# A change to a kernel

A Trainium2 kernel in raw Bass. Each change is traced through the code before it is run; then its result is given, and at the end why.

## The inputs

The reference program's inputs, by name, type and shape:

~~~text
L0_attn_x: float32 [16, 256, 128]
L0_attn_Wq: float32 [128, 1024]
L0_attn_bq: float32 [1024]
L0_attn_Wk: float32 [128, 1024]
L0_attn_bk: float32 [1024]
L0_attn_Wv: float32 [128, 1024]
L0_attn_bv: float32 [1024]
L0_attn_Wo: float32 [1024, 128]
L0_ffn_router_w: float32 [8, 128]
L0_ffn_router_b: float32 [8]
L0_ffn_gate_w: float32 [8, 512, 128]
L0_ffn_up_w: float32 [8, 512, 128]
L0_ffn_down_w: float32 [8, 128, 512]
L1_attn_w_dk: float32 [128, 128]
L1_attn_b_dk: float32 [128]
L1_attn_w_dv: float32 [128, 128]
L1_attn_b_dv: float32 [128]
L1_attn_w_uk: float32 [128, 128]
L1_attn_b_uk: float32 [128]
L1_attn_w_uv: float32 [128, 128]
L1_attn_b_uv: float32 [128]
L1_attn_w_o: float32 [128, 128]
L1_attn_b_o: float32 [128]
L1_ffn_router_w: float32 [128, 8]
L1_ffn_router_b: float32 [8]
L1_ffn_w1: float32 [8, 128, 256]
L1_ffn_b1: float32 [8, 256]
L1_ffn_w2: float32 [8, 256, 128]
L1_ffn_b2: float32 [8, 128]
L1_ffn_sw1: float32 [2, 128, 256]
L1_ffn_sb1: float32 [2, 256]
L1_ffn_sw2: float32 [2, 256, 128]
L1_ffn_sb2: float32 [2, 128]
~~~

## The kernel

This version passes the check below. Parts that the changes do not touch are left out, as marked.

~~~python
from contextlib import ExitStack
import concourse.bass as bass
from concourse import mybir
F32 = mybir.dt.float32
F32R = mybir.dt.float32r
BF16 = mybir.dt.bfloat16
I32 = mybir.dt.int32
U32 = mybir.dt.uint32
ALU = mybir.AluOpType
ACT = mybir.ActivationFunctionType
AX = mybir.AxisListType
P = 128
B, T = 16, 256
NT = B * T
QB = T // P
# ... lines 16 to 22 left out
HP = H0 // 2
# ... lines 24 to 26 left out
H1, DH1 = 16, 8
# ... lines 28 to 47 left out
        self.eng, self.sem, self.base, self.per, self.k, self.i = eng, sem, 0, 0, 0, None
    def loop(self, i, per, first=0):
# ... lines 50 to 52 left out
    def end(self, count):
        assert self.k == self.per, (self.k, self.per)
        self.base, self.k, self.i = self.base + self.per * count, 0, None
# ... lines 56 to 71 left out
def attention0(nc, ctx, g, d):
    sb = lambda name, shape, dt=F32: ctx.enter_context(nc.sbuf_tensor("a0_" + name, shape, dt))
    g.sems = []
    def sem(name):
        g.sems.append(nc.alloc_semaphore("a0_" + name))
        return g.sems[-1]
# ... lines 78 to 83 left out
    bias = sb("bias", [P, 3, HP])
# ... lines 85 to 99 left out
    ot = sb("ot", [P, HP, T])
# ... lines 101 to 122 left out
    before = sb("before", [P, P], F32R)
    stage = sb("stage", [P, 2, W0C // 2])
    S = g.psum[:, 0:4, :]
# ... lines 126 to 131 left out
    qk_ps, qk_done, v_ps, v_done = sem("qk_ps"), sem("qk_done"), sem("v_ps"), sem("v_done")
    sc_ps, nmx_done, exp_done, prob_done = sem("sc_ps"), sem("nmx_done"), sem("exp_done"), sem("prob_done")
    pt_ps, pt_done, pv_ps, ot_done = sem("pt_ps"), sem("pt_done"), sem("pv_ps"), sem("ot_done")
    y_ps, res_done, xres_done = sem("y_ps"), sem("res_done"), sem("xres_done")
    var_done, rstd_done, nrm_done = sem("var_done"), sem("rstd_done"), sem("nrm_done")
    ntr_ps, nt_act, nt_done = sem("ntr_ps"), sem("nt_act"), sem("nt_done")
# ... lines 138 to 140 left out
    lg_ps, lg_done, oh_done, cum_done, rank_ps, rk_done, idx_done = (sem(n) for n in (
        "lg_ps", "lg_done", "oh_done", "cum_done", "rank_ps", "rk_done", "idx_done"))
# ... lines 143 to 363 left out
            def maxima(slot, n):
                dve.wait_ge(sc_ps, n)
                nc.vector.reduce_max(nmx[:, slot, 0, :], S[:, 2 * slot:2 * slot + 2, 0:P], AX.X, negate=True)
                nc.vector.reduce_max(nmx[:, slot, 1, :], S[:, 2 * slot:2 * slot + 2, P:SW], AX.X, negate=True).then_inc(nmx_done, 1)
# ... lines 368 to 418 left out
            def slots(n):
                dve.wait_ge(rk_done, n)
                chain.done(nc.vector.tensor_tensor(ohr[:], oh[:].bitcast(F32), rk[:], ALU.mult))
                chain.done(nc.vector.reduce_sum(slot[:], ohr[:], AX.X))
                nc.vector.tensor_copy(idx[:], slot[:]).then_inc(idx_done, 1)
# ... lines 424 to 508 left out
            def router(n):
                for q in range(QB):
                    out, at = QK[:, q * E0:(q + 1) * E0], slice(q * P, (q + 1) * P)
                    last = split_mm(nc, out, xr_h[:, at], xr_l[:, at], rw_h[:], rw_l[:], True, True)
                last.then_inc(lg_ps, 1)
# ... lines 514 to 594 left out
def routed0(nc, ctx, g, d):
    sb = lambda name, shape, dt=F32: ctx.enter_context(nc.sbuf_tensor("m0_" + name, shape, dt))
    sem = lambda name: ctx.enter_context(nc.semaphore("m0_" + name))
# ... lines 598 to 810 left out
def routed1(nc, ctx, g, d):
    sb = lambda name, shape, dt=F32: ctx.enter_context(nc.sbuf_tensor("m1_" + name, shape, dt))
    sem = lambda name: ctx.enter_context(nc.semaphore("m1_" + name))
# ... lines 814 to 831 left out
    with nc.Block() as block:
# ... lines 833 to 851 left out
        def _(pe):
            w = {}
            bias = g.q_stk[:, 0].rearrange("p h t -> p (h t)")
# ... lines 855 to 898 left out
        def _(act):
# ... lines 900 to 903 left out
            def turned(j):
# ... lines 905 to 935 left out
def attention1(nc, ctx, g, d):
    sb = lambda name, shape, dt=F32: ctx.enter_context(nc.sbuf_tensor("a1_" + name, shape, dt))
    g.sems = []
    def sem(name):
        g.sems.append(nc.alloc_semaphore("a1_" + name))
        return g.sems[-1]
    SCALE = DH1 ** -0.5
    HG = 4
    NGR = H1 // HG
    NPR = H1 // 2
# ... lines 946 to 948 left out
    sel = sb("sel", [P, 4, NGR, P], F32R)
    pick = sb("pick", [P, H1], F32R)
    warm = sb("warm", [P, HG])
    small32 = sb("small32", [P, 3, P])
# ... lines 953 to 955 left out
    wu = sb("wu", [P, 3, P])
# ... lines 957 to 963 stand in the diff
    qk_h, qk_l = sb("qk_h", [P, 2, T], F32R), sb("qk_l", [P, 2, T], F32R)
    q_stk = g.q_stk
    k_stk = sb("k_stk", [P, 2, NGR, T], F32R)
    in_head = sb("in_head", [P, HG])
    v = sb("v", [P, 2, QB, H1, VW])
# ... lines 969 to 975 stand in the diff
    ot = sb("ot", [P, T])
# ... lines 977 to 997 left out
    before32, before = sb("before32", [P, P]), sb("before", [P, P], F32R)
# ... lines 999 to 1013 left out
    done, at_start = sb("done", [P, TB, E1]), sb("at_start", [P, TB])
# ... lines 1015 to 1024 stand in the diff
        "stack_ps", "stack_act", "stack_dve", "s1_ps", "mx_done", "nmx_done", "mt_ps", "mt_done"))
    st_ps, exp_done, pv_ps, osb_done = (sem(n) for n in ("st_ps", "exp_done", "pv_ps", "osb_done"))
    o_ps, o_done, ot_ps, ot_done, y_ps, rt_done, rows_ps, var_done, rstd_done, nrm_done, ntr_ps, nt_act, nt_done = (
        sem(n) for n in ("o_ps", "o_done", "ot_ps", "ot_done", "y_ps", "rt_done", "rows_ps", "var_done", "rstd_done",
                         "nrm_done", "ntr_ps", "nt_act", "nt_done"))
    stage_in, w_in = sem("stage_in"), sem("w_in")
    y_in, filled = [sem("y_in0"), sem("y_in1")], sem("filled")
    th_done, pr_done, yw_done, res_done, cvar_done, crstd_done, rows_done, rtr_ps, rt_act, rx_done = (sem(n) for n in (
        "th_done", "pr_done", "yw_done", "res_done", "cvar_done", "crstd_done", "rows_done", "rtr_ps", "rt_act", "rx_done"))
    lg_ps, lg_done, lt_ps, lt_done, oh_done, cum_done, rank_ps, rk_done, idx_done = (sem(n) for n in (
# ... lines 1035 to 1046 left out
    def columns_of(n):
        return bass.ds(n * T + PAD, T)
    def within(n):
        return not isinstance(n, int) or n < B
    with nc.Block() as block:
        @block.sync
        def _(sp):
# ... lines 1054 to 1060 left out
            sp.dma_start(prob[:].rearrange("p a h t -> p (a h t)")[:, 0:H1 * P], d["sel"]).then_inc(sel_in, 16)
            def rows_of(m, p):
                rows = g.yt[bass.ds(m * (2 * T), 2 * T)] if not isinstance(m, int) else g.yt[m * 2 * T:(m + 1) * 2 * T]
                sp.dma_start(yin[:, p], rows.rearrange("(q p k) f -> p q k f", p=P, k=2)).then_inc(y_in[p], 16)
            def clear(c):
                for e in range(E1):
# ... lines 1067 to 1078 stand in the diff
            rows_of(1, 1)
            sp.dma_start(g.xs[IDLE:XROWS].rearrange("(p r) f -> p (r f)", p=P), d["fill_idle"]).then_inc(filled, 16)
            clear(0)
# ... lines 1082 to 1090 stand in the diff
                if a:
                    sp.wait_ge(biases, a)
# ... lines 1093 to 1096 left out
        def _(pe):
            def latents(at, n):
                for j in range(2):
                    last = split_mm(nc, MISC[:, j * T:(j + 1) * T], wd_h[:, j, :], wd_l[:, j, :], g.xth[:, at],
                                    g.xtl[:, at], True, True)
# ... lines 1102 to 1138 stand in the diff
                    last = nc.tensor.transpose(R0[0:2 * H1, q * P:(q + 1) * P], mh[:, q, :].bitcast(F32), g.ident[:])
                last.then_inc(mt_ps, 1)
            def scores(t, p):
# ... lines 1142 to 1148 stand in the diff
                last.then_inc(st_ps, 1)
            def outputs(k, p, n):
                pe.wait_ge(exp_done, n * NPR + 2 * k + 2)
                pe.wait_ge(osb_done, n * NGR + k + 1)
# ... lines 1153 to 1159 left out
            def tail_heads(n):
                pe.wait_ge(osb_done, n * NGR - (NGR - 1))
                for q in range(QB):
# ... lines 1163 to 1172 stand in the diff
                out = MISC[:, 0:T]
                nc.tensor.matmul(out, wu[:, 2, :], ot[:], start=True, stop=False)
                nc.tensor.matmul(out, ident_r[:], g.xth[:, at], start=False, stop=False)
                nc.tensor.matmul(out, ident_r[:], g.xtl[:, at], start=False, stop=True).then_inc(y_ps, 1)
# ... lines 1177 to 1180 left out
            def tail_store(p, n):
                pe.wait_ge(nrm_done, n)
                for q in range(QB):
                    last = nc.tensor.transpose(MISC[:, q * P:(q + 1) * P], nrm[:, p, q, 0:P], g.ident[:])
                last.then_inc(ntr_ps, 1)
            def incoming(n):
                pe.wait_ge(rows_done, n)
                for q in range(QB):
                    last = nc.tensor.transpose(MISC[:, q * P:(q + 1) * P], rows[:, q, :], g.ident[:])
                last.then_inc(rtr_ps, 1)
            def router(at, bank):
                split_mm(nc, bank[0:E1, 0:T], rw_h[:], rw_l[:], g.xth[:, at], g.xtl[:, at], True, True).then_inc(lg_ps, 1)
# ... lines 1193 to 1196 left out
            def ranks(n, bank):
                pe.wait_ge(cum_done, n)
                out = bank[:, 0:QB * 2 * E1]
                nc.tensor.matmul(out, before[:], oh[:].rearrange("p g e -> p (g e)"), start=True, stop=False)
                nc.tensor.matmul(out, g.ones[:], g.cum[:, 0:QB * 2, :].rearrange("p g e -> p (g e)"), start=False, stop=True
                                 ).then_inc(rank_ps, 1)
# ... lines 1203 to 1293 stand in the diff
                e, f = w // FB1, w % FB1
# ... lines 1295 to 1307 left out
            def expert_rows(n):
# ... lines 1309 to 1311 left out
                for b in range(GB):
                    last = nc.tensor.transpose(R1[:, b * P:(b + 1) * P], yt[:, n % 2, b * P:(b + 1) * P], g.ident[:])
                last.then_inc(er_ps, 1)
            pe.wait_ge(exp_done, B * NPR - 1)
            up(0)
            up(1)
# ... lines 1318 to 1324 stand in the diff
                    pe.wait_ge(nt_done, B + 1)
# ... lines 1326 to 1350 left out
                if k == 17:
                    pe.wait_ge(lt_done, B)
                    ranks(B, R0)
                if k == 20:
                    pe.wait_ge(rk_done, B)
                    nc.tensor.matmul(R0[:, 0:E1], g.ones[:], g.cum[:, QB * 2, :], start=True, stop=True).then_inc(count_ps, 1)
# ... lines 1357 to 1375 stand in the diff
                nc.scalar.activation(prob[:, k % 2, 2 * (t % 2):2 * (t % 2) + 2, :], ST[:, 2 * (t % 2):2 * (t % 2) + 2, :],
                                     ACT.Exp, scale=SCALE).then_inc(exp_done, 1)
# ... lines 1378 to 1386 stand in the diff
            def tail_store(at, n):
                act.wait_ge(ntr_ps, n)
                nc.scalar.activation(g.xth[:, at], MISC[:, 0:T], ACT.Copy).then_inc(nt_act, 1)
            def incoming(at, n):
                act.wait_ge(rtr_ps, n)
                nc.scalar.activation(g.xth[:, at], MISC[:, 0:T], ACT.Copy).then_inc(rt_act, 1)
            def router(n, bank):
                act.wait_ge(lg_ps, n)
                nc.scalar.activation(lgt[:], bank[0:E1, 0:T], ACT.Identity, bias=rb[0:E1, :]).then_inc(lg_done, 1)
            nc.scalar.activation(th[:], g.gap[:], ACT.Tanh, scale=0.5).then_inc(th_done, 1)
            act.wait_ge(loaded, LOADS * 16)
            act.wait_ge(consts, 2)
# ... lines 1399 to 1440 stand in the diff
                act.wait_ge(up_ps, k + 1)
# ... lines 1442 to 1444 left out
                nc.scalar.activation(hid[:, w, :], UP[k % AHEAD], ACT.Gelu, bias=b1[:, u:u + 1]).then_inc(act_done, 1)
# ... lines 1446 to 1448 left out
                nc.scalar.activation(hid_h[:, w, :], hid[:, w, :], ACT.Copy).then_inc(hi_done, 1)
            def expert_mean(n):
                act.wait_ge(down_ps, n * W + W)
                if n >= 2:
                    act.wait_ge(er_ps, n - 1)
# ... lines 1454 to 1460 stand in the diff
                if k + AHEAD < KS:
# ... lines 1462 to 1473 left out
        def _(pool):
            def rotate_x(at, n, count):
# ... lines 1476 to 1481 left out
            def rotate_k(n):
                pool.wait_ge(k_done, n)
                if not isinstance(n, int) or n > 1:
                    pool.wait_ge(k_split, n - 1)
                nc.gpsimd.tensor_tensor(kcos[:], k32[:], cos[:], ALU.mult).then_inc(kcos_done, 1)
# ... lines 1487 to 1489 left out
            def weigh_rows(m, p, turn):
# ... lines 1491 to 1502 left out
            def incoming_power(n):
                pool.wait_ge(cvar_done, n)
                nc.gpsimd.tensor_tensor(crstd[:], cveps[:], halfs[:], ALU.pow).then_inc(crstd_done, 1)
# ... lines 1506 to 1541 left out
            weigh_rows(0, 0, 16)
            incoming_power(1)
            weigh_rows(1, 1, 16)
            pool.wait_ge(rx_done, 1)
# ... lines 1546 to 1578 stand in the diff
            power(B + 1)
# ... lines 1580 to 1589 left out
        def _(dve):
# ... lines 1591 to 1600 left out
            def rotate_q_first(n):
                dve.wait_ge(k_done, n)
                rotate_first(MISC[:, T:2 * T], xsin, xsin_done)
            def rotate_q_rest(n):
                rotate_rest(0, xsin, xcos, rq, (xsin_done, xcos_done, q_split), n)
            def values(p, n):
                dve.wait_ge(v_ps, n)
# ... lines 1608 to 1613 stand in the diff
                dve.wait_ge(stack_ps, n * NGR + (k + 1 - NGR))
# ... lines 1615 to 1634 stand in the diff
                for q in range(QB):
# ... lines 1636 to 1642 left out
            def variances(n):
# ... lines 1644 to 1651 left out
            def normalise(p, n):
# ... lines 1653 to 1657 left out
            def incoming_variances(n):
# ... lines 1659 to 1666 left out
            def incoming_rows(n):
# ... lines 1668 to 1672 left out
            def incoming_low(at, n):
                dve.wait_ge(rt_act, n)
                nc.vector.tensor_tensor(g.xtl[:, at], MISC[:, 0:T], g.xth[:, at].bitcast(F32), ALU.subtract).then_inc(rx_done, 1)
# ... lines 1676 to 1678 left out
            def route(p, n):
# ... lines 1680 to 1693 left out
            def slots(n, bank):
# ... lines 1695 to 1700 left out
            def tail_store(at, n):
                dve.wait_ge(nt_act, n)
                nc.vector.tensor_tensor(g.xtl[:, at], MISC[:, 0:T], g.xth[:, at].bitcast(F32), ALU.subtract
                                        ).then_inc(nt_done, 1)
# ... lines 1705 to 1722 left out
            nc.vector.tensor_tensor(wd_l[:], small32[:, 0:2, :], wd_h[:].bitcast(F32), ALU.subtract).then_inc(consts, 1)
            dve.wait_ge(sel_in, 16)
            nc.vector.tensor_copy(sel[:].rearrange("p a k n -> p (a k n)"),
                                  prob[:].rearrange("p a h t -> p (a h t)")[:, 0:H1 * P]).then_inc(sel_done, 1)
            incoming_variances(1)
            incoming_rows(1)
# ... lines 1729 to 1784 stand in the diff
                dve.wait_ge(hi_done, k + 1)
                nc.vector.tensor_tensor(hid_l[:, w, :], hid[:, w, :], hid_h[:, w, :].bitcast(F32), ALU.subtract
                                        ).then_inc(hid_done, 1)
            def add_experts(n):
# ... lines 1789 to 1791 left out
                nc.vector.tensor_tensor(g.x1[:, at], g.x1[:, at], R1, ALU.add).then_inc(added, 1)
# ... lines 1793 to 1866 left out
def final1(nc, ctx, g, d):
    sb = lambda name, shape, dt=F32: ctx.enter_context(nc.sbuf_tensor("f1_" + name, shape, dt))
    sem = lambda name: ctx.enter_context(nc.semaphore("f1_" + name))
# ... lines 1870 to 1881 left out
    with nc.Block() as block:
# ... lines 1883 to 1907 left out
        def _(act):
            nc.scalar.activation(th[:], g.gap[:], ACT.Tanh, scale=0.5).then_inc(th_done, 1)
            for n in range(NG):
# ... lines 1911 to 1913 left out
                for b in range(GB):
                    last = nc.scalar.activation(out[:, n % 2, b, :], res[:, n % 2, b, :], ACT.Identity,
                                                scale=rstd[:, n % 2, b:b + 1], bias=shift[:, n % 2, b:b + 1])
# ... lines 1917 to 1978 left out
    turn = np.zeros((P, P), np.float32)
    half = DH1 // 2
# ... lines 1981 to 1989 left out
    sel = np.zeros((P, 4, H1 // 4, P), np.float32)
# ... lines 1991 to 2026 left out
        g.psum = ctx.enter_context(nc.psum_tensor("psum", [P, 8, 512], F32))
        g.spare = keep("spare", [P, 1])
        g.ident = keep("ident", [P, P])
# ... lines 2030 to 2049 left out
        g.q_stk = keep("q_stk", [P, 2, H1, T], F32R)
# ... lines 2051 to 2073 left out
~~~

## The check

Each version is built for the chip and then run in the instruction-level simulator with its race detector on. The run must end, and the outputs must be finite and agree with the reference within bounds. A version can fail by a data race, a semaphore race, a deadlock, NaN or inf, wrong values, a read of memory that it has not written, or a refusal by the build. The simulator fills memory that was never written with NaN and refuses most reads of bytes that still belong to an earlier tile. The race detector takes semaphore waits and drains, with what follows from them, as order. Queue order serves between TensorE's matmuls and transposes, except in the row-tile case below; on another engine it does not order a compute instruction's write after an earlier compute instruction's read, whatever the distance. It also counts as data races, when nothing orders them, two engines on one PSUM bank and 32-partition quadrant, reads included; two matmuls from different row tiles of one tiling mode into one bank and quadrant; and two Pool instructions in which different Q7 cores both read or both write the same 16 partitions, the cores being counted from each operand's start partition. A wait on an engine's compute instruction covers its earlier compute instructions. Most reads of SBUF or PSUM bytes last written under another tensor's name are refused, padding included.

## Change 1, to the kernel above

~~~diff
--- before.py
+++ after.py
@@ -957,7 +957,7 @@
     bias = sb("bias", [P, 4])
     buv = sb("buv", [P, P])
     cos, sin = sb("cos", [P, T]), sb("sin", [P, T])
-    lat = sb("lat", [P, 2, T])
+    klat, vlat = sb("klat", [P, T]), sb("vlat", [P, 2, T])
     k32, x32 = sb("k32", [P, T]), sb("x32", [P, T])
     xcos, kcos, xsin, ksin = (sb(n, [P, T]) for n in ("xcos", "kcos", "xsin", "ksin"))
     rq, rk = sb("rq", [P, T]), sb("rk", [P, T])
@@ -969,7 +969,7 @@
     mx = sb("mx", [P, QB, H1])
     mh = sb("mh", [P, QB, 2 * H1], F32R)
     nmx = sb("nmx", [P, QB, H1])
-    mt = sb("mt", [P, T], F32R)
+    mt = sb("mt", [P, 2, T], F32R)
     osb = sb("osb", [P, NGR, T])
     rs = sb("rs", [P, QB, H1])
     o = sb("o", [P, QB, P])
@@ -1015,10 +1015,11 @@
     idle, row = sb("idle", [P, TB]), sb("row", [P, TB])
     ST = g.psum[:, 0:4, :]
     R0, R1, PV, MISC = (g.psum[:, k, :] for k in (4, 5, 6, 7))
+    IN_R1 = (4, 9, 13, 15)
     loaded, consts, dve_chain, pool_chain = sem("loaded"), sem("consts"), sem("dve_chain"), sem("pool_chain")
     sel_in, sel_done = sem("sel_in"), sem("sel_done")
-    lat_ps, lat_done, k_ps, k_done, v_ps, v_done = (sem(n) for n in (
-        "lat_ps", "lat_done", "k_ps", "k_done", "v_ps", "v_done"))
+    lat_ps, lat_done, k_ps, k_done, v_ps, v_done, turn_ps = (sem(n) for n in (
+        "lat_ps", "lat_done", "k_ps", "k_done", "v_ps", "v_done", "turn_ps"))
     xsin_done, ksin_done, xcos_done, kcos_done, q_split, k_split = (sem(n) for n in (
         "xsin_done", "ksin_done", "xcos_done", "kcos_done", "q_split", "k_split"))
     stack_ps, stack_act, stack_dve, s1_ps, mx_done, nmx_done, mt_ps, mt_done = (sem(n) for n in (
@@ -1067,12 +1068,12 @@
                     at = c * GT + e * STRIDE
                     rows = g.xs[bass.ds(at, GT)] if not isinstance(c, int) else g.xs[at:at + GT]
                     sp.dma_start(rows.rearrange("(p r) f -> p (r f)", p=P), d["fill"][e]).then_inc(filled, 16)
-            def loads(j, last=False):
+            def loads(j):
                 for half in range(2):
                     n = j * 2 + half
-                    if not last:
-                        sp.wait_ge(yw_done, n + 1)
-                        rows_of(n + 2, half)
+                    if within(n + 4):
+                        sp.wait_ge(yw_done, n + 3)
+                        rows_of(n + 4, half)
                 sp.wait_ge(filled, j * (E1 * 16) + (E1 + 1) * 16)
                 clear(j + 1)
             rows_of(0, 0)
@@ -1082,9 +1083,13 @@
             sp.dma_start(stage, d["w1"][:, E1 * W1C:]).then_inc(stage_in, 16)
             for e in range(E1):
                 sp.dma_start(g.w[:, e * W1C:(e + 1) * W1C], d["w1"][:, e * W1C:(e + 1) * W1C]).then_inc(w_in, 16)
-            with sp.Fori(0, B // 2 - 1) as j:
+            for m in (2, 3):
+                sp.wait_ge(yw_done, m - 1)
+                rows_of(m, m % 2)
+            with sp.Fori(0, B // 2 - 2) as j:
                 loads(j)
-            loads(B // 2 - 1, True)
+            for j in (B // 2 - 2, B // 2 - 1):
+                loads(j)
             sp.wait_ge(w_in, E1 * 16)
             sp.wait_ge(pv_ps, B * NGR)
             for a in range(2):
@@ -1102,37 +1107,35 @@
                 last.then_inc(lat_ps, 1)
             def keys(at, n):
                 pe.wait_ge(lat_done, n)
-                nc.tensor.matmul(MISC[:, 0:T], wu[:, 0, :], lat[:, 0, :], start=True, stop=True)
+                nc.tensor.matmul(MISC[:, 0:T], wu[:, 0, :], klat[:], start=True, stop=True)
                 nc.tensor.matmul(MISC[:, T:2 * T], rot[:], g.xth[:, at], start=True, stop=False)
                 nc.tensor.matmul(MISC[:, T:2 * T], rot[:], g.xtl[:, at], start=False, stop=True).then_inc(k_ps, 1)
-            def values(n):
-                pe.wait_ge(k_done, n)
-                pe.wait_ge(xsin_done, n)
-                for q in range(QB):
-                    nc.tensor.matmul(MISC[:, q * P:(q + 1) * P], lat[:, 1, q * P:(q + 1) * P], wu[:, 1, :],
-                                     start=True, stop=True)
-                nc.tensor.matmul(MISC[:, T:2 * T], small32[:, 2, :], k32[:], start=True, stop=True).then_inc(v_ps, 1)
-            def stacks(groups, n):
-                pe.wait_ge(q_split, n)
-                pe.wait_ge(k_split, n)
-                for k in groups:
-                    if k >= 2:
-                        pe.wait_ge((stack_act, stack_dve)[k % 2], n * 2 - 1)
-                    for j in range(2):
-                        out = (R0, R1)[k % 2][:, j * T:(j + 1) * T]
-                        nc.tensor.matmul(out, sel[:, 2 * j, k, :], qk_h[:, j, :], start=True, stop=False)
-                        last = nc.tensor.matmul(out, sel[:, 2 * j + 1, k, :], qk_l[:, j, :], start=False, stop=True)
-                    last.then_inc(stack_ps, 1)
-            def first_scores(h, p, n):
-                if h == 0:
-                    pe.wait_ge(stack_act, n * 2)
-                    pe.wait_ge(stack_dve, n * 2)
-                if h >= 2:
-                    pe.wait_ge(mx_done, n * H1 + (h - 1 - H1))
-                for q in range(QB):
-                    last = nc.tensor.matmul((R0, R1)[h % 2][:, q * T:(q + 1) * T], q_stk[:, p, h, q * P:(q + 1) * P],
+            def values(p):
+                for q in range(QB):
+                    last = nc.tensor.matmul(MISC[:, q * P:(q + 1) * P], vlat[:, p, q * P:(q + 1) * P], wu[:, 1, :],
+                                            start=True, stop=True)
+                last.then_inc(v_ps, 1)
+            def turn():
+                nc.tensor.matmul(MISC[:, T:2 * T], small32[:, 2, :], k32[:], start=True, stop=True).then_inc(turn_ps, 1)
+            def stack(k, bank):
+                for j in range(2):
+                    out = bank[:, j * T:(j + 1) * T]
+                    nc.tensor.matmul(out, sel[:, 2 * j, k, :], qk_h[:, j, :], start=True, stop=False)
+                    last = nc.tensor.matmul(out, sel[:, 2 * j + 1, k, :], qk_l[:, j, :], start=False, stop=True)
+                last.then_inc(stack_ps, 1)
+            def first_scores(h, p, bank):
+                for q in range(QB):
+                    last = nc.tensor.matmul(bank[:, q * T:(q + 1) * T], q_stk[:, p, h, q * P:(q + 1) * P],
                                             k_stk[:, p, h // HG, :], start=True, stop=True)
                 last.then_inc(s1_ps, 1)
+            def heads(p, n, *wanted):
+                for h in wanted:
+                    if h % HG == 0:
+                        pe.wait_ge((stack_act, stack_dve)[h // HG % 2], n * 2 - 1 + h // (2 * HG))
+                    before = [b for b in range(h) if (b in IN_R1) == (h in IN_R1)]
+                    if before:
+                        pe.wait_ge(mx_done, n * H1 - H1 + before[-1] + 1)
+                    first_scores(h, p, R1 if h in IN_R1 else R0)
             def maxima(n):
                 pe.wait_ge(nmx_done, n)
                 for q in range(QB):
@@ -1142,7 +1145,7 @@
                 for h in (2 * t, 2 * t + 1):
                     out = ST[:, 2 * (t % 2) + h % 2, :]
                     nc.tensor.matmul(out.rearrange("p (k q) -> p k q", k=QB), pick[:, h:h + 1].to_broadcast([P, P]),
-                                     mt[:].unsqueeze(1).to_broadcast([P, QB, T]), start=True, stop=False)
+                                     mt[:, p].unsqueeze(1).to_broadcast([P, QB, T]), start=True, stop=False)
                     for k in range(QB):
                         last = nc.tensor.matmul(out[:, k * T:(k + 1) * T], k_stk[:, p, h // HG, k * P:(k + 1) * P], q_stk[:, p, h, :],
                                                 start=False, stop=k == QB - 1)
@@ -1163,10 +1166,10 @@
                     for k in range(NGR):
                         last = nc.tensor.transpose((R0, R1)[q][:, k * P:(k + 1) * P], osb[:, k, q * P:(q + 1) * P], g.ident[:])
                 last.then_inc(o_ps, 1)
-            def tail_columns(n):
+            def tail_columns(n, bank):
                 pe.wait_ge(o_done, n)
                 for q in range(QB):
-                    last = nc.tensor.transpose(R0[:, q * P:(q + 1) * P], o[:, q, :], g.ident[:])
+                    last = nc.tensor.transpose(bank[:, q * P:(q + 1) * P], o[:, q, :], g.ident[:])
                 last.then_inc(ot_ps, 1)
             def tail_project(at, n):
                 pe.wait_ge(ot_done, n)
@@ -1203,91 +1206,157 @@
             pe.wait_ge(loaded, LOADS * 16)
             pe.wait_ge(consts, 2)
             pe.wait_ge(init, 1)
-            at = columns_of(0)
             incoming(1)
             pe.wait_ge(rx_done, 1)
-            latents(at, 1)
-            keys(at, 1)
-            values(1)
+            latents(columns_of(0), 1)
+            keys(columns_of(0), 1)
+            pe.wait_ge(k_done, 1)
+            pe.wait_ge(xsin_done, 1)
+            values(0)
+            turn()
             pe.wait_ge(sel_done, 1)
-            stacks(range(NGR), 1)
-            for h in range(H1):
-                first_scores(h, 0, 1)
+            pe.wait_ge(q_split, 1)
+            pe.wait_ge(k_split, 1)
+            stack(0, R0)
+            stack(1, R1)
+            pe.wait_ge(stack_act, 1)
+            stack(2, R0)
+            pe.wait_ge(stack_dve, 1)
+            stack(3, R1)
             pe.wait_ge(v_done, 1)
             pe.wait_ge(ksin_done, 1)
             incoming(2)
-            pe.wait_ge(rx_done, 2)
-            latents(columns_of(1), 2)
-            keys(columns_of(1), 2)
+            pe.wait_ge(stack_act, 2)
+            pe.wait_ge(stack_dve, 2)
+            for h in range(H1):
+                if h >= 2:
+                    pe.wait_ge(mx_done, h - 1)
+                first_scores(h, 0, (R0, R1)[h % 2])
+                if h == 3:
+                    pe.wait_ge(rx_done, 2)
+                    latents(columns_of(1), 2)
+                if h == 7:
+                    keys(columns_of(1), 2)
+            pe.wait_ge(k_done, 2)
+            pe.wait_ge(xsin_done, 2)
+            turn()
             maxima(1)
+            pe.wait_ge(q_split, 2)
+            pe.wait_ge(k_split, 2)
+            stack(0, R1)
+            pe.wait_ge(stack_act, 3)
+            stack(1, R1)
+            pe.wait_ge(stack_dve, 3)
+            stack(2, R1)
+            pe.wait_ge(ksin_done, 2)
+            incoming(3)
+            pe.wait_ge(rx_done, 3)
+            latents(columns_of(2), 3)
+            keys(columns_of(2), 3)
+            pe.wait_ge(stack_act, 4)
             def batches(i, routed):
                 for p in range(2):
                     n = i * 2 + p
-                    ahead, behind = columns_of(n + 2), columns_of(n - 1)
+                    second, turned, fresh = within(n + 1), within(n + 2), within(n + 3)
+                    first = lambda *wanted: heads(1 - p, n + 2, *wanted) if second else None
                     for t in range(NPR):
                         if t == 0:
-                            if within(n + 1):
-                                values(n + 2)
+                            if second:
+                                pe.wait_ge(mx_done, n * H1 + H1)
+                                stack(3, R1)
                             pe.wait_ge(mt_done, n + 1)
                             pe.wait_ge(v_done, n + 1)
                         if t >= 2:
                             pe.wait_ge(exp_done, n * NPR + t - 1)
-                        if t >= 5 and within(n + 1):
-                            for h in range(4 * t - 16, 4 * t - 14):
-                                first_scores(h, 1 - p, n + 2)
                         scores(t, p)
-                        if t == 2:
-                            if within(n + 1):
-                                pe.wait_ge(v_done, n + 2)
-                                pe.wait_ge(ksin_done, n + 2)
-                            tail_project(behind, n + 1)
-                            if within(n + 1):
-                                stacks((0, 1), n + 2)
-                        if t == 4:
-                            outputs(1, p, n)
-                        if t == 7 and within(n + 2):
-                            pe.wait_ge(rx_done, n + 3)
-                            latents(ahead, n + 3)
-                        if t >= 4 and within(n + 1):
-                            for h in range(4 * t - (16 if t == 4 else 14), 4 * t - 12):
-                                first_scores(h, 1 - p, n + 2)
-                        if t == 6 and within(n + 2):
-                            pe.wait_ge(nt_done, n + 1)
-                            incoming(n + 3)
-                        if t == 2 and routed:
-                            pe.wait_ge(lt_done, n - 1)
-                        if t == 6 and routed:
-                            pe.wait_ge(rk_done, n - 1)
-                        if t in (2, 6):
-                            outputs(t // 2 - 1, p, n)
                         if t == 0:
+                            first(0)
+                            if turned:
+                                pe.wait_ge(k_done, n + 3)
+                                pe.wait_ge(xsin_done, n + 3)
+                            elif second:
+                                pe.wait_ge(nt_done, n)
+                            if second:
+                                values(1 - p)
+                            if turned:
+                                turn()
+                        if t == 1:
+                            first(1)
+                            if second:
+                                pe.wait_ge(mx_done, n * H1 + H1 + 2)
+                                pe.wait_ge(stack_dve, n * 2 + 4)
                             tail_heads(n + 1)
                             if routed:
                                 router(columns_of(n - 2), PV)
-                        if t == 1:
+                        if t == 2:
                             if routed:
                                 pe.wait_ge(lg_done, n - 1)
-                            tail_columns(n + 1)
+                            tail_columns(n + 1, R1)
                             if routed:
                                 router_rows(n - 1, PV)
+                            first(2)
                         if t == 3:
-                            if within(n + 1):
-                                stacks((2, 3), n + 2)
+                            first(3)
+                            if routed:
+                                pe.wait_ge(lt_done, n - 1)
+                            outputs(0, p, n)
+                            if second:
+                                pe.wait_ge(v_done, n + 2)
+                            if turned:
+                                pe.wait_ge(ksin_done, n + 3)
+                            tail_project(columns_of(n - 1), n + 1)
+                            first(4)
+                            if turned:
+                                pe.wait_ge(q_split, n + 3)
+                                pe.wait_ge(k_split, n + 3)
+                                pe.wait_ge(mx_done, n * H1 + H1 + 5)
+                                stack(0, R1)
+                        if t == 4:
                             pe.wait_ge(rt_done, n + 1)
                             tail_rows(n + 1)
+                            first(5)
+                            if routed:
+                                pe.wait_ge(osb_done, n * NGR + 2)
+                                ranks(n - 1, PV)
                         if t == 5:
+                            if routed:
+                                pe.wait_ge(rk_done, n - 1)
+                            outputs(1, p, n)
+                            first(6)
+                            if turned:
+                                pe.wait_ge(stack_act, n * 2 + 5)
+                                stack(1, R1)
+                            first(7)
+                        if t == 6:
                             tail_store(1 - p, n + 1)
-                            if routed:
-                                pe.wait_ge(osb_done, n * NGR + 3)
-                                ranks(n - 1, PV)
-                    if within(n + 2):
-                        keys(ahead, n + 3)
+                            first(8)
+                            if turned:
+                                pe.wait_ge(stack_dve, n * 2 + 5)
+                            first(9, 10)
+                            if turned:
+                                pe.wait_ge(mx_done, n * H1 + H1 + 10)
+                                stack(2, R1)
+                        if t == 7:
+                            outputs(2, p, n)
+                            if fresh:
+                                pe.wait_ge(nt_done, n + 1)
+                                incoming(n + 4)
+                            first(11, 12)
+                            if fresh:
+                                pe.wait_ge(rx_done, n + 4)
+                                latents(columns_of(n + 3), n + 4)
+                            if turned:
+                                pe.wait_ge(stack_act, n * 2 + 6)
+                            first(13, 14, 15)
+                    if fresh:
+                        keys(columns_of(n + 3), n + 4)
                     outputs(NGR - 1, p, n)
-                    if within(n + 1):
+                    if second:
                         maxima(n + 2)
             batches(0, False)
-            with pe.Fori(1, B // 2 - 1) as i:
+            with pe.Fori(1, B // 2 - 2) as i:
                 batches(i, True)
+            batches(B // 2 - 2, True)
             batches(B // 2 - 1, True)
             def up(k):
                 n, w = k // W, k % W
@@ -1318,7 +1387,7 @@
             pe.wait_ge(exp_done, B * NPR)
             up(2)
             tail_heads(B + 1)
-            tail_columns(B + 1)
+            tail_columns(B + 1, R0)
             for k in range(KS):
                 down(k)
                 if k + AHEAD == (NG - 1) * W:
@@ -1357,19 +1426,18 @@
             expert_rows(NG - 1)
         @block.scalar
         def _(act):
-            def latents(n):
+            def latents(p, n):
                 act.wait_ge(lat_ps, n)
-                for j in range(2):
-                    last = nc.scalar.activation(lat[:, j, :], MISC[:, j * T:(j + 1) * T], ACT.Identity, bias=bias[:, j:j + 1])
-                last.then_inc(lat_done, 1)
+                nc.scalar.activation(klat[:], MISC[:, 0:T], ACT.Identity, bias=bias[:, 0:1])
+                nc.scalar.activation(vlat[:, p, :], MISC[:, T:2 * T], ACT.Identity, bias=bias[:, 1:2]).then_inc(lat_done, 1)
             def keys(n):
                 act.wait_ge(k_ps, n)
                 nc.scalar.activation(k32[:], MISC[:, 0:T], ACT.Identity, bias=bias[:, 2:3]).then_inc(k_done, 1)
-            def stacks(k, p, n):
+            def stacks(k, p, bank, n):
                 act.wait_ge(stack_ps, n * NGR + (k + 1 - NGR))
                 for j in range(HG):
-                    nc.scalar.activation(q_stk[:, p, k * HG + j, :], R0[:, 0:T], ACT.Identity, scale=in_head[:, j:j + 1])
-                nc.scalar.activation(k_stk[:, p, k, :], R0[:, T:2 * T], ACT.Copy).then_inc(stack_act, 1)
+                    nc.scalar.activation(q_stk[:, p, k * HG + j, :], bank[:, 0:T], ACT.Identity, scale=in_head[:, j:j + 1])
+                nc.scalar.activation(k_stk[:, p, k, :], bank[:, T:2 * T], ACT.Copy).then_inc(stack_act, 1)
             def exps(t, n):
                 act.wait_ge(st_ps, n * NPR + t + 1)
                 k = t // 2
@@ -1378,9 +1446,9 @@
             def outputs(k, n):
                 act.wait_ge(pv_ps, n * NGR + k + 1)
                 nc.scalar.activation(osb[:, k, :], PV[:, (k % 2) * T:(k % 2 + 1) * T], ACT.Copy).then_inc(osb_done, 1)
-            def tail_columns(n):
+            def tail_columns(n, bank):
                 act.wait_ge(ot_ps, n)
-                nc.scalar.activation(ot[:], R0[:, 0:T], ACT.Copy).then_inc(ot_done, 1)
+                nc.scalar.activation(ot[:], bank[:, 0:T], ACT.Copy).then_inc(ot_done, 1)
             def tail_residual(n):
                 act.wait_ge(y_ps, n)
                 nc.scalar.activation(rt[:], MISC[:, 0:T], ACT.Identity, bias=bias[:, 3:4]).then_inc(rt_done, 1)
@@ -1399,42 +1467,48 @@
             act.wait_ge(init, 1)
             nc.scalar.activation(warm[:], bias[:], ACT.Exp)
             incoming(columns_of(0), 1)
-            latents(1)
+            latents(0, 1)
             keys(1)
-            stacks(0, 0, 1)
-            stacks(2, 0, 1)
+            stacks(0, 0, R0, 1)
+            stacks(2, 0, R0, 1)
             incoming(columns_of(1), 2)
-            latents(2)
+            latents(1, 2)
             keys(2)
+            stacks(0, 1, R1, 2)
+            stacks(2, 1, R1, 2)
+            incoming(columns_of(2), 3)
+            latents(0, 3)
+            keys(3)
             def batches(i, routed):
                 for p in range(2):
                     n = i * 2 + p
                     for t in range(NPR):
                         exps(t, n)
-                        if t == 1:
-                            tail_columns(n + 1)
+                        if t == 1 and routed:
+                            router(n - 1, PV)
                         if t == 2:
+                            tail_columns(n + 1, R1)
+                        if t == 3:
+                            outputs(0, n)
                             tail_residual(n + 1)
-                            if within(n + 1):
-                                stacks(0, 1 - p, n + 2)
-                        if t == 6 and within(n + 2):
-                            incoming(columns_of(n + 2), n + 3)
-                        if t in (2, 4, 6):
-                            outputs(t // 2 - 1, n)
-                        if t == 3 and within(n + 1):
-                            stacks(2, 1 - p, n + 2)
-                        if t == 0 and routed:
-                            router(n - 1, PV)
+                            if within(n + 2):
+                                stacks(0, p, R1, n + 3)
                         if t == 5:
+                            outputs(1, n)
+                        if t == 6:
                             tail_store(columns_of(n - 1), n + 1)
-                        if t == 7 and within(n + 2):
-                            latents(n + 3)
-                    if within(n + 2):
-                        keys(n + 3)
+                            if within(n + 2):
+                                stacks(2, p, R1, n + 3)
+                    outputs(2, n)
+                    if within(n + 3):
+                        incoming(columns_of(n + 3), n + 4)
+                        latents(1 - p, n + 4)
+                        keys(n + 4)
                     outputs(NGR - 1, n)
             batches(0, False)
-            with act.Fori(1, B // 2 - 1) as i:
+            with act.Fori(1, B // 2 - 2) as i:
                 batches(i, True)
+            batches(B // 2 - 2, True)
             batches(B // 2 - 1, True)
             def expert_hidden(k):
                 w = k % W
@@ -1454,7 +1528,7 @@
                 nc.scalar.activation(yt[:, n % 2, :], YE[n % 2], ACT.Identity, bias=sb2m[:, 1:2], scale=1.0 / S1
                                      ).then_inc(ye_done, 1)
             expert_hidden(0)
-            tail_columns(B + 1)
+            tail_columns(B + 1, R0)
             expert_hidden(1)
             expert_hidden(2)
             for k in range(KS):
@@ -1546,33 +1620,44 @@
             rotate_x(columns_of(0), 1, 1)
             rotate_k(1)
             incoming_power(2)
+            weigh_rows(2, 0, 32)
             pool.wait_ge(stage_in, 16)
             nc.gpsimd.tensor_tensor(g.ws[:, 0, :], stage, one[:].to_broadcast(stage.shape), ALU.mult).then_inc(pool_chain, 1)
             pool.wait_ge(pool_chain, 2)
             nc.gpsimd.tensor_tensor(g.ws[:, 1, :], stage, g.ws[:, 0, :].bitcast(F32), ALU.subtract)
+            pool.wait_ge(rx_done, 2)
+            rotate_x(columns_of(1), 2, 3)
+            rotate_k(2)
+            incoming_power(3)
+            weigh_rows(3, 1, 32)
+            pool.wait_ge(rx_done, 3)
+            rotate_x(columns_of(2), 3, 4)
+            rotate_k(3)
             def batches(i, routed):
                 for half in range(2):
                     n = i * 2 + half
-                    if within(n + 1):
-                        pool.wait_ge(rx_done, n + 2)
-                        rotate_x(columns_of(n + 1), n + 2, n + 3)
-                        rotate_k(n + 2)
-                    if within(n + 2):
-                        weigh_rows(n + 2, half, i * 16 + 32)
+                    if within(n + 3):
+                        incoming_power(n + 4)
                     if routed:
                         running_counts(n - 1)
-                    if within(n + 2):
-                        incoming_power(n + 3)
                     power(n + 1)
                     if routed or n > 0:
                         name_rows(1 - half, n)
                         keep_rows(1 - half, n)
                     if routed:
                         scatter_rows(half, n - 1, i * (E1 * 16) + 16)
+                    if within(n + 4):
+                        weigh_rows(n + 4, half, i * 16 + 48)
+                    if routed:
                         pool.wait_ge(scattered, n * SCATTERS - SCATTERS)
+                    if within(n + 3):
+                        pool.wait_ge(rx_done, n + 4)
+                        rotate_x(columns_of(n + 3), n + 4, n + 5)
+                        rotate_k(n + 4)
             batches(0, False)
-            with pool.Fori(1, B // 2 - 1) as i:
+            with pool.Fori(1, B // 2 - 2) as i:
                 batches(i, True)
+            batches(B // 2 - 2, True)
             batches(B // 2 - 1, True)
             pool.wait_ge(st_ps, B * NPR)
             nc.gpsimd.memset(brows.bitcast(F32), 0.0).then_inc(zero_rows, 1)
@@ -1608,6 +1693,7 @@
                 nc.vector.tensor_tensor(v[:, p, :, :, 0:DH1], MISC[:, 0:BT].rearrange("p (q h e) -> p q h e", q=QB, h=H1),
                                         buv[:].rearrange("p (a h e) -> p a h e", a=1, h=H1).to_broadcast([P, QB, H1, DH1]),
                                         ALU.add).then_inc(v_done, 1)
+            def rotate_k(n):
                 rotate_first(MISC[:, T:2 * T], ksin, ksin_done)
                 rotate_rest(1, ksin, kcos, rk, (ksin_done, kcos_done, k_split), n)
             def stacks(k, p, n):
@@ -1615,20 +1701,18 @@
                 nc.vector.tensor_tensor(q_stk[:, p, k * HG:(k + 1) * HG, :], R1[:, 0:T].unsqueeze(1).to_broadcast([P, HG, T]),
                                         in_head[:].unsqueeze(2).to_broadcast([P, HG, T]), ALU.mult)
                 nc.vector.tensor_copy(k_stk[:, p, k, :], R1[:, T:2 * T]).then_inc(stack_dve, 1)
-            def maxima(h, n):
+            def maxima(h, bank, n):
                 dve.wait_ge(s1_ps, n * H1 + (h + 1 - H1))
-                nc.vector.reduce_max(mx[:, :, h:h + 1], (R0, R1)[h % 2].rearrange("p (q k) -> p q k", q=QB), AX.X
-                                     ).then_inc(mx_done, 1)
-            def negate(n, rotate=True):
+                nc.vector.reduce_max(mx[:, :, h:h + 1], bank.rearrange("p (q k) -> p q k", q=QB), AX.X).then_inc(mx_done, 1)
+            def negate(n):
                 dve.wait_ge(mx_done, n * H1)
                 nc.vector.tensor_scalar(mh[:, :, 0:H1], mx[:], -1.0, None, ALU.mult)
                 chain.done(nc.vector.tensor_scalar(nmx[:], mx[:], -1.0, None, ALU.mult))
                 nc.vector.tensor_tensor(mh[:, :, H1:2 * H1], nmx[:], mh[:, :, 0:H1].bitcast(F32), ALU.subtract
                                         ).then_inc(nmx_done, 1)
-                if rotate:
-                    rotate_q_first(n + 1)
+            def turned_maxima(p, n):
                 dve.wait_ge(mt_ps, n)
-                nc.vector.tensor_copy(mt[0:2 * H1, :], R0[0:2 * H1, 0:T]).then_inc(mt_done, 1)
+                nc.vector.tensor_copy(mt[0:2 * H1, p, :], R0[0:2 * H1, 0:T]).then_inc(mt_done, 1)
             def tail_heads(n):
                 dve.wait_ge(o_ps, n)
                 by_head = [r.rearrange("p (h e) -> p h e", h=H1) for r in (R0, R1)]
@@ -1729,56 +1813,90 @@
             incoming_low(columns_of(0), 1)
             rotate_q_first(1)
             rotate_q_rest(1)
+            dve.wait_ge(turn_ps, 1)
             values(0, 1)
+            rotate_k(1)
             stacks(1, 0, 1)
             stacks(3, 0, 1)
-            for h in range(H1):
-                maxima(h, 1)
             incoming_variances(2)
             incoming_rows(2)
-            incoming_low(columns_of(1), 2)
+            for h in range(H1):
+                maxima(h, (R0, R1)[h % 2], 1)
+                if h == 3:
+                    incoming_low(columns_of(1), 2)
+                if h == 7:
+                    rotate_q_first(2)
             negate(1)
+            rotate_q_rest(2)
+            dve.wait_ge(turn_ps, 2)
+            rotate_k(2)
+            turned_maxima(0, 1)
+            stacks(1, 1, 2)
+            incoming_variances(3)
+            incoming_rows(3)
+            incoming_low(columns_of(2), 3)
+            rotate_q_first(3)
             LOOPED = 2 * (10 + 2 + 5)
             def batches(i, routed):
                 for p in range(2):
                     n = i * 2 + p
-                    if within(n + 1):
-                        rotate_q_rest(n + 2)
+                    second, turned, fresh = within(n + 1), within(n + 2), within(n + 3)
+                    def maximum(*wanted):
+                        for h in wanted if second else ():
+                            maxima(h, R1 if h in IN_R1 else R0, n + 2)
+                    if second:
+                        stacks(3, 1 - p, n + 2)
+                    maximum(0)
+                    if turned:
+                        rotate_q_rest(n + 3)
+                    maximum(1)
+                    if turned:
+                        dve.wait_ge(turn_ps, n + 3)
+                    if second:
                         values(1 - p, n + 2)
+                    if turned:
+                        rotate_k(n + 3)
+                    if fresh:
+                        incoming_variances(n + 4)
                     tail_heads(n + 1)
+                    maximum(2)
                     if routed:
                         route_rows(n - 1, PV)
-                    if within(n + 1):
-                        stacks(1, 1 - p, n + 2)
-                        stacks(3, 1 - p, n + 2)
+                        route(p, n - 1)
+                    maximum(3, 4)
+                    if fresh:
+                        incoming_rows(n + 4)
+                    variances(n + 1)
+                    maximum(5)
                     if routed:
-                        route(p, n - 1)
-                    if within(n + 2):
-                        incoming_variances(n + 3)
-                    variances(n + 1)
-                    for t in range(4, NPR):
-                        for h in range(4 * (t - 4), 4 * (t - 3)):
-                            if within(n + 1):
-                                maxima(h, n + 2)
-                            if h == 9:
-                                tail_store(columns_of(n - 1), n + 1)
-                            if h == 12 and within(n + 2):
-                                incoming_low(columns_of(n + 2), n + 3)
-                            if h == 7 and routed:
-                                slots(n - 1, PV)
-                        if t == 4:
-                            normalise(1 - p, n + 1)
-                            if within(n + 2):
-                                incoming_rows(n + 3)
-                    if within(n + 1):
-                        negate(n + 2, within(n + 2))
+                        slots(n - 1, PV)
+                    if turned:
+                        maximum(6)
+                        stacks(1, p, n + 3)
+                        maximum(7)
+                    else:
+                        maximum(6, 7)
+                    normalise(1 - p, n + 1)
+                    maximum(8, 9)
+                    tail_store(columns_of(n - 1), n + 1)
+                    maximum(10, 11)
+                    if fresh:
+                        incoming_low(columns_of(n + 3), n + 4)
+                    maximum(12, 13, 14, 15)
+                    if second:
+                        negate(n + 2)
+                    if fresh:
+                        rotate_q_first(n + 4)
+                    if second:
+                        turned_maxima(1 - p, n + 2)
             batches(0, False)
             dve.sem_inc(dve_chain, 2 * 5)
             chain.k += 2 * 5
-            with dve.Fori(1, B // 2 - 1) as i:
+            with dve.Fori(1, B // 2 - 2) as i:
                 chain.loop(i, LOOPED, 1)
                 batches(i, True)
-            chain.end(B // 2 - 1)
+            chain.end(B // 2 - 2)
+            batches(B // 2 - 2, True)
             batches(B // 2 - 1, True)
             def expert_low(k):
                 w = k % W
~~~

### Trace

1. Hunks in order.
- `lat` splits into `klat` and a two-slot `vlat`. `mt` gets two slots.
- `IN_R1 = (4, 9, 13, 15)` and semaphore `turn_ps` are new.
- SP: rows 2 and 3 are fetched before the loop, then `rows_of(n + 4)`. Loops end at `B // 2 - 2`.
- PE: `values` and `turn` part; `stack(k, bank)` uses R1; `heads` puts four heads in R1 and twelve in R0. The prologue reaches one batch further, and the body is reordered.
- Scalar: `vlat[:, p]`, the bank argument, new order.
- Pool: rows weighed four ahead, rotations three ahead.
- DVE: `rotate_k` and `turned_maxima` are split off, new order.

2. Do new names have writers? `klat` and `vlat[:, p]` are written by `latents(p, n)`, whose `lat_done` sits on the second activation and so covers both. Slots: calls (0,1), (1,2), (0,3), then `(1 - p, n + 4)`. PE reads `vlat[:, 1 - p]` for batch n+2, which has the same parity. At n=0, slot 1 holds batch 2; at n=1, slot 0 holds batch 3. The overwrite for n+4 comes after PE's later `latents`, behind that read on the in-order TensorE.

3. `mt[:, p]` is contracted over all partitions, while DVE writes only `0:2 * H1`. The clearing line is left out, so whether it follows the new shape cannot be read. Space grows by 2 KiB per partition; the total cannot be formed.

4. SP and Pool counts. `rows_of(2,0)` brings `y_in[0]` to 32, as `weigh_rows(2, 0, 32)` expects. At n=0, `rows_of(4,0)` waits `yw_done` 3, so row 2 was consumed, and Pool waits 48. The runtime loop has i up to 5, so n ≤ 11 and n+4 ≤ 15. The unrolled i=6 and i=7 use integer `within`. Does weighing overwrite rows that DVE still reads? Every `weigh_rows(m)` after the first follows `incoming_power(m)`, which waits `cvar_done` m. The inner lines of `weigh_rows` are left out.

5. Prologue MISC. `incoming(2)` waits `v_done` 1 and `ksin_done` 1; `latents` 2 waits `rx_done` 2; `keys` waits `lat_done`; `turn` waits `k_done` 2 and `xsin_done` 2; `incoming(3)` waits `ksin_done` 2. Each reader is closed. Heads interleave: DVE does `incoming_low` after head 3, where PE waits `rx_done` after issuing head 3, so no cycle forms. Is `k32` overwritten while Pool multiplies it? Before `keys` 3, PE has waited `k_split` 2, which implies `kcos_done` 2.

6. R1 in a middle trip, batch n.
- `stack(3, R1)` waits `mx_done` 16n+16.
- `tail_heads` waits head 1's maximum and `stack_dve` 2n+4.
- `tail_columns` into R1 waits `o_done`.
- Head 4 follows `ot_done`, waited in `tail_project`.
- `stack(0)` waits `mx_done` 16n+21, which is head 4.
- `stack(1)` waits `stack_act` 2n+5.
- Head 9 waits `stack_dve` 2n+5.
- `stack(2)` waits 16n+26, which is head 9.
- Head 13 waits `stack_act` 2n+6; head 15 waits head 13's maximum.

No reader remains when PE writes.

7. R0. Head 0 follows `mt_done` n+1. Each later R0 head waits `before[-1] + 1`, the last R0 head's maximum. Head 2 also follows `o_done`. `maxima` follows `nmx_done`, hence all sixteen reductions. A bank collision is an error in the Trainium skill's PSUM page; these waits separate the accesses.

8. Does writing `q_stk[:, p]` for batch n+3 race with batch n's scores? `stack(0)` is issued after scores t=3, while group 0 is read at t=0 and 1; `stack(1)` after t=5 (group 1 at 2, 3); `stack(2)` after t=6 (group 2 at 4, 5); `stack(3)` at the next t=0. The writers wait `stack_ps`, and the Trainium skill says matmuls complete in program order. `qk_h` and `qk_l` are rewritten by `rotate_q_rest(n + 3)` after DVE's `stacks(3, …)` waited for the last reader.

9. PV. The router follows `tail_heads`' `osb_done` 4n+1. `outputs(0)` waits `lt_done`. `ranks` waits `osb_done` 4n+2, the copied output 0 given the one-unit offset in the passing counts. `outputs(1)` waits `rk_done`. Outputs 2 and 3 wait the previous copy.

10. MISC in the loop. `values` and `turn` wait `k_done` and `xsin_done` n+3. DVE waits `turn_ps` before reading `values`, so it never reads the bank while `turn` writes. `tail_project` waits `v_done` n+2 and `ksin_done` n+3; `incoming` waits `nt_done` n+1. At n=14, `nt_done` 14 is waited. At n=15 no such wait stands: does the router read columns 13 too early? `mt_done` 16 comes from DVE after `tail_store` for 15, and covers it.

11. Cycles. DVE's order 0, rest, 1, values, `rotate_k`, `tail_heads`, 2, route, 3, 4 matches PE's. `variances` needs `tail_rows`, which PE issues after `stack(0)`, needing only head 4. `normalise` follows head 7, before PE's `tail_store`. `incoming_low` follows head 11, and PE issues 11 and 12 before waiting `rx_done`. Scalar copies output 2 before `incoming`, and output 3 last, as PE issues them. Pool's rotations for n+3 end in batch n-1. Nothing closes a loop.

12. DVE reuse. `mx` is rewritten after `turned_maxima` waited `mt_ps`, which follows `nmx_done`. `xsin` is rewritten after later chain waits. Batch-wise chain calls are unchanged, so `LOOPED` holds. Adjacent `incoming_rows` and `variances` would matter only with shared scratch, in lines left out.

13. Weighing: no fault was met. The riskiest new access is the group writes into `q_stk[:, p]` during batch n, closed by `stack_ps` behind the scores. Hidden scratch and `mt` clearing keep some doubt. The forecast is a pass.

Verdict before the run: it passes the check (chance of passing: 75 in 100).

### Result

The version passed the check. It also gave the right result on a Trainium2 chip.

## Why change 1 passed

A near version failed with a data race:

~~~text
PsumBankConflict: PSUM bank conflict (core 0): Activation READ(psum) and the earlier PE WRITE(psum) both use PSUM bank 4, partitions 0-31, and nothing orders them: the earlier instruction is PE instruction #5048 and engine Activation is only synchronized with PE instructions through #5046.
Prior Instruction I-5312 :  PE Matmult out=[dt.float32@psum_set+2304:[[4096, 128], [1, 256]]] in=[dt.float32r@a1_k_stk_set+1024:[[2048, 128], [1, 256]], dt.float32r@q_stk_set+4736:[[8192, 128], [1, 128]]] start_tensor_calc=True stop_tensor_calc=True tile_size=(128, 128) tile_position=(0, 0)  update:S[a1_s1_ps]++1
[cut]
~~~

From that version to this one:

~~~diff
--- before.py
+++ after.py
@@ -1167,8 +1167,8 @@
                         last = nc.tensor.transpose((R0, R1)[q][:, k * P:(k + 1) * P], osb[:, k, q * P:(q + 1) * P], g.ident[:])
                 last.then_inc(o_ps, 1)
-            def tail_columns(n):
+            def tail_columns(n, bank):
                 pe.wait_ge(o_done, n)
                 for q in range(QB):
-                    last = nc.tensor.transpose(R0[:, q * P:(q + 1) * P], o[:, q, :], g.ident[:])
+                    last = nc.tensor.transpose(bank[:, q * P:(q + 1) * P], o[:, q, :], g.ident[:])
                 last.then_inc(ot_ps, 1)
             def tail_project(at, n):
@@ -1292,5 +1292,5 @@
                             if routed:
                                 pe.wait_ge(lg_done, n - 1)
-                            tail_columns(n + 1)
+                            tail_columns(n + 1, R1)
                             if routed:
                                 router_rows(n - 1, PV)
@@ -1388,5 +1388,5 @@
             up(2)
             tail_heads(B + 1)
-            tail_columns(B + 1)
+            tail_columns(B + 1, R0)
             for k in range(KS):
                 down(k)
@@ -1447,7 +1447,7 @@
                 act.wait_ge(pv_ps, n * NGR + k + 1)
                 nc.scalar.activation(osb[:, k, :], PV[:, (k % 2) * T:(k % 2 + 1) * T], ACT.Copy).then_inc(osb_done, 1)
-            def tail_columns(n):
+            def tail_columns(n, bank):
                 act.wait_ge(ot_ps, n)
-                nc.scalar.activation(ot[:], R0[:, 0:T], ACT.Copy).then_inc(ot_done, 1)
+                nc.scalar.activation(ot[:], bank[:, 0:T], ACT.Copy).then_inc(ot_done, 1)
             def tail_residual(n):
                 act.wait_ge(y_ps, n)
@@ -1488,5 +1488,5 @@
                             router(n - 1, PV)
                         if t == 2:
-                            tail_columns(n + 1)
+                            tail_columns(n + 1, R1)
                         if t == 3:
                             outputs(0, n)
@@ -1529,5 +1529,5 @@
                                      ).then_inc(ye_done, 1)
             expert_hidden(0)
-            tail_columns(B + 1)
+            tail_columns(B + 1, R0)
             expert_hidden(1)
             expert_hidden(2)
~~~

The easiest break is Scalar's copy of the transposed columns into `ot`. Scalar reads the bank after `ot_ps`, and PE's next writer of that bank must wait for `ot_done`.

Here the bank is R1. After `tail_columns(n + 1, R1)`, PE issues heads 2 and 3 into R0. Then `tail_project` runs `pe.wait_ge(ot_done, n)`, and only after it does head 4 write R1.

The near version used R0 (bank 4). Its next writer there was `first(2)`, whose `mx_done` wait of 16n+18 orders PE after DVE's head 1, not after Scalar.

The message fits. Offset 2304 is 4·512+256, the second half of bank 4. The `q_stk` offset 4736 is 4096+2·256+128: slot 1, head 2, second query block; the update is `s1_ps`. Scalar is synchronised through #5046, likely the last transpose, and #5048 is head 2's second matmul. With slot 1 and no router instructions between, this is likely n=0.

The check states the rule, and the Trainium skill's PSUM page agrees: a TensorE write and a ScalarE read on one bank and quadrant collide. The chip raises an error and readers mostly get wrong data. The near version on a chip: not run.

The kernel before the change also copied from R0, but there `tail_project`, with its `ot_done` wait, preceded `stacks((0, 1), n + 2)`, the next R0 write.

The trace in hindsight. The forecast was right. Step 6 decided it: "Head 4 follows `ot_done`, waited in `tail_project`" closes R1, the bank that Scalar now copies from; the near version copied from R0 and left that bank open.

Step 11 is false in "`stack(0)`, needing only head 4": it also waits `q_split` n+3 and `k_split` n+3. DVE raises both before `variances`, so no cycle follows. Its "matches PE's" is not exact either: PE issues `values` and `turn` before head 1, while DVE reduces head 1 before it reads the values. PE's head 1 waits only for head 0's maximum, so this closes no cycle.

Step 13 named the `q_stk` writes as riskiest, while the demonstrated risk was Scalar's `ot` copy.

Steps 3, 4 and 12 rested on left-out lines: the clearing of `mt`, the inside of `weigh_rows`, the `xsin` and chain waits, the scratch of `incoming_rows` and `variances`. The pass settles these for the check's run, and the space total with them. The chip gave the right result as well.

To carry over. When matmuls are interleaved into a bank that another engine still copies from, find the bank's next TensorE write and check that a wait that covers that engine's copy, directly or through an engine that has itself waited for the copy, and not only a different reader, stands before it.
